# Retuned software-pipeline offsets in the attention phase (max-score lead, PV lag and the accumulator-copy point derived from it)

A Trainium2 kernel in raw Bass, reviewed for correctness before it was run.

## The reference

~~~python
import numpy as np
import jax
import jax.numpy as jnp
def _softmax(x, axis=-1):
    return jax.nn.softmax(x, axis=axis)
def _gelu(x):
    return jax.nn.gelu(x, approximate=True)
def _silu(x):
    return jax.nn.silu(x)
def _sigmoid(x):
    return jax.nn.sigmoid(x)
def _layernorm(x, axis=-1, eps=1e-05):
    m = jnp.mean(x, axis=axis, keepdims=True)
    v = jnp.var(x, axis=axis, keepdims=True)
    return (x - m) / jnp.sqrt(v + eps)
def _scatter_add(tgt, idx, src, axis=0):
    return tgt.at[idx].add(src)
def _segment_sum(src, seg, n):
    return jax.ops.segment_sum(src, seg, n)
kernel_name = 'mk_hybrid_d1_jaxref_r8_ca2995'
def setup_inputs(seed: int=0):
    np.random.seed(seed)
    _w = jnp.asarray
    def _L0_attn_a_setup():
        import jax, jax.numpy as jnp
        import numpy as np
        B, S, E = (8, 128, 128)
        H = 16
        D = E // H
        def _split_heads(t, b, s):
            return t.reshape(b, s, H, D).transpose(0, 2, 1, 3)
        key = jax.random.key(seed)
        ks = jax.random.split(key, 5)
        scale = 1.0 / np.sqrt(E)
        return {'x': jax.random.normal(ks[0], (B, S, E), dtype=jnp.float32), 'Wq': jax.random.normal(ks[1], (E, E), dtype=jnp.float32) * scale, 'Wk': jax.random.normal(ks[2], (E, E), dtype=jnp.float32) * scale, 'Wv': jax.random.normal(ks[3], (E, E), dtype=jnp.float32) * scale, 'Wo': jax.random.normal(ks[4], (E, E), dtype=jnp.float32) * scale}
    _L0_attn_a_in = _L0_attn_a_setup()
    def _L0_attn_b_setup():
        import jax, jax.numpy as jnp
        import numpy as np
        DIM = 128
        H = 16
        DH = DIM // H
        K = 4
        B = 8
        N = 256
        EPS = 1e-06
        def _depthwise_conv_silu(x, w, n):
            pad = K // 2
            y = jax.lax.conv_general_dilated(x.transpose(0, 2, 1), w, window_strides=(1,), padding=[(pad, pad)], dimension_numbers=('NCH', 'OIH', 'NCH'), feature_group_count=x.shape[-1])
            y = y[..., :n]
            return jax.nn.silu(y).transpose(0, 2, 1)
        def _l2norm(x):
            return x / (jnp.linalg.norm(x, axis=-1, keepdims=True) + EPS)
        def _forward(x, Wq, bq, Wk, bk, Wv, bv, Wa, ba, Wb, bb, conv_q, conv_k, conv_v, Wo, bo):
            b_, n_, c_ = x.shape
            q = _l2norm(_depthwise_conv_silu(jax.nn.silu(x @ Wq.T + bq), conv_q, n_))
            k = _l2norm(_depthwise_conv_silu(jax.nn.silu(x @ Wk.T + bk), conv_k, n_))
            v = _depthwise_conv_silu(jax.nn.silu(x @ Wv.T + bv), conv_v, n_)
            a = jax.nn.sigmoid(x @ Wa.T + ba)
            bgate = jax.nn.sigmoid(x @ Wb.T + bb)
            q = q.reshape(b_, n_, H, DH).transpose(1, 0, 2, 3)
            k = k.reshape(b_, n_, H, DH).transpose(1, 0, 2, 3)
            v = v.reshape(b_, n_, H, DH).transpose(1, 0, 2, 3)
            a = a.transpose(1, 0, 2)
            bgate = bgate.transpose(1, 0, 2)
            S0 = jnp.zeros((b_, H, DH, DH), x.dtype)
            def step(S, inp):
                qt, kt, vt, at, bt = inp
                at = at[..., None, None]
                bt = bt[..., None, None]
                Sk = jnp.einsum('bhde,bhe->bhd', S, kt)
                outer_Sk_k = Sk[..., :, None] * kt[..., None, :]
                outer_v_k = vt[..., :, None] * kt[..., None, :]
                S_new = at * S - at * bt * outer_Sk_k + bt * outer_v_k
                ot = jnp.einsum('bhd,bhde->bhe', qt, S_new)
                return (S_new, ot)
            _, O = jax.lax.scan(step, S0, (q, k, v, a, bgate))
            O = O.transpose(1, 0, 2, 3).reshape(b_, n_, c_)
            return O @ Wo.T + bo
        key = jax.random.key(seed)
        ks = jax.random.split(key, 16)
        s = 1.0 / np.sqrt(DIM)
        d = dict(x=jax.random.normal(ks[0], (B, N, DIM), jnp.float32), Wq=jax.random.normal(ks[1], (DIM, DIM), jnp.float32) * s, bq=jnp.zeros((DIM,), jnp.float32), Wk=jax.random.normal(ks[2], (DIM, DIM), jnp.float32) * s, bk=jnp.zeros((DIM,), jnp.float32), Wv=jax.random.normal(ks[3], (DIM, DIM), jnp.float32) * s, bv=jnp.zeros((DIM,), jnp.float32), Wa=jax.random.normal(ks[4], (H, DIM), jnp.float32) * s, ba=jnp.zeros((H,), jnp.float32), Wb=jax.random.normal(ks[5], (H, DIM), jnp.float32) * s, bb=jnp.zeros((H,), jnp.float32), conv_q=jax.random.normal(ks[6], (DIM, 1, K), jnp.float32) * 0.5, conv_k=jax.random.normal(ks[7], (DIM, 1, K), jnp.float32) * 0.5, conv_v=jax.random.normal(ks[8], (DIM, 1, K), jnp.float32) * 0.5, Wo=jax.random.normal(ks[9], (DIM, DIM), jnp.float32) * s, bo=jnp.zeros((DIM,), jnp.float32))
        return d
    _L0_attn_b_in = _L0_attn_b_setup()
    def _L0_ffn_setup():
        import jax, jax.numpy as jnp
        import numpy as np
        NUM_EXPERTS = 8
        TOP_K = 2
        key = jax.random.key(seed)
        k1, k2, k3, k4, k5 = jax.random.split(key, 5)
        B, S, H, F, E = (4, 128, 128, 256, NUM_EXPERTS)
        return {'hidden_states': jax.random.normal(k1, (B, S, H), dtype=jnp.float32), 'gate_w': jax.random.normal(k2, (H, E), dtype=jnp.float32) * 0.02, 'w1': jax.random.normal(k3, (E, H, F), dtype=jnp.float32) * 0.02, 'w2': jax.random.normal(k4, (E, F, H), dtype=jnp.float32) * 0.02, 'w3': jax.random.normal(k5, (E, H, F), dtype=jnp.float32) * 0.02}
    _L0_ffn_in = _L0_ffn_setup()
    _d = {'L0_attn_a_x': _L0_attn_a_in['x'], 'L0_attn_a_Wq': _L0_attn_a_in['Wq'], 'L0_attn_a_Wk': _L0_attn_a_in['Wk'], 'L0_attn_a_Wv': _L0_attn_a_in['Wv'], 'L0_attn_a_Wo': _L0_attn_a_in['Wo'], 'L0_attn_b_Wq': _L0_attn_b_in['Wq'], 'L0_attn_b_bq': _L0_attn_b_in['bq'], 'L0_attn_b_Wk': _L0_attn_b_in['Wk'], 'L0_attn_b_bk': _L0_attn_b_in['bk'], 'L0_attn_b_Wv': _L0_attn_b_in['Wv'], 'L0_attn_b_bv': _L0_attn_b_in['bv'], 'L0_attn_b_Wa': _L0_attn_b_in['Wa'], 'L0_attn_b_ba': _L0_attn_b_in['ba'], 'L0_attn_b_Wb': _L0_attn_b_in['Wb'], 'L0_attn_b_bb': _L0_attn_b_in['bb'], 'L0_attn_b_conv_q': _L0_attn_b_in['conv_q'], 'L0_attn_b_conv_k': _L0_attn_b_in['conv_k'], 'L0_attn_b_conv_v': _L0_attn_b_in['conv_v'], 'L0_attn_b_Wo': _L0_attn_b_in['Wo'], 'L0_attn_b_bo': _L0_attn_b_in['bo'], 'L0_ffn_gate_w': _L0_ffn_in['gate_w'], 'L0_ffn_w1': _L0_ffn_in['w1'], 'L0_ffn_w2': _L0_ffn_in['w2'], 'L0_ffn_w3': _L0_ffn_in['w3']}
    _x0 = _d['L0_attn_a_x']
    _d['L0_attn_a_x'] = jax.random.normal(jax.random.fold_in(jax.random.key(seed), 1), (4, 1024, 128), dtype=_x0.dtype)
    del _x0
    return _d
def reference(L0_attn_a_x, L0_attn_a_Wq, L0_attn_a_Wk, L0_attn_a_Wv, L0_attn_a_Wo, L0_attn_b_Wq, L0_attn_b_bq, L0_attn_b_Wk, L0_attn_b_bk, L0_attn_b_Wv, L0_attn_b_bv, L0_attn_b_Wa, L0_attn_b_ba, L0_attn_b_Wb, L0_attn_b_bb, L0_attn_b_conv_q, L0_attn_b_conv_k, L0_attn_b_conv_v, L0_attn_b_Wo, L0_attn_b_bo, L0_ffn_gate_w, L0_ffn_w1, L0_ffn_w2, L0_ffn_w3):
    def _L0_attn_a_ref(x, Wq, Wk, Wv, Wo):
        import jax, jax.numpy as jnp
        import numpy as np
        B, S, E = (8, 128, 128)
        H = 16
        D = E // H
        def _split_heads(t, b, s):
            return t.reshape(b, s, H, D).transpose(0, 2, 1, 3)
        b, s, e = x.shape
        q = _split_heads(x @ Wq.T, b, s)
        k = _split_heads(x @ Wk.T, b, s)
        v = _split_heads(x @ Wv.T, b, s)
        d = q.shape[-1]
        q_c = q - q.mean(axis=-1, keepdims=True)
        k_c = k - k.mean(axis=-1, keepdims=True)
        cov = jnp.einsum('bhqd,bhkd->bhqk', q_c, k_c) / d
        q_var = (q_c * q_c).sum(axis=-1, keepdims=True) / (d - 1)
        k_var = (k_c * k_c).sum(axis=-1, keepdims=True) / (d - 1)
        var = jnp.einsum('bhqo,bhko->bhqk', q_var, k_var) / d
        attn = jax.nn.softmax(cov + var, axis=-1)
        out = jnp.einsum('bhqk,bhkd->bhqd', attn, v)
        out = out.transpose(0, 2, 1, 3).reshape(b, s, e)
        return out @ Wo.T
    def _L0_attn_b_ref(x, Wq, bq, Wk, bk, Wv, bv, Wa, ba, Wb, bb, conv_q, conv_k, conv_v, Wo, bo):
        import jax, jax.numpy as jnp
        import numpy as np
        DIM = 128
        H = 16
        DH = DIM // H
        K = 4
        B = 8
        N = 256
        EPS = 1e-06
        def _depthwise_conv_silu(x, w, n):
            pad = K // 2
            y = jax.lax.conv_general_dilated(x.transpose(0, 2, 1), w, window_strides=(1,), padding=[(pad, pad)], dimension_numbers=('NCH', 'OIH', 'NCH'), feature_group_count=x.shape[-1])
            y = y[..., :n]
            return jax.nn.silu(y).transpose(0, 2, 1)
        def _l2norm(x):
            return x / (jnp.linalg.norm(x, axis=-1, keepdims=True) + EPS)
        def _forward(x, Wq, bq, Wk, bk, Wv, bv, Wa, ba, Wb, bb, conv_q, conv_k, conv_v, Wo, bo):
            b_, n_, c_ = x.shape
            q = _l2norm(_depthwise_conv_silu(jax.nn.silu(x @ Wq.T + bq), conv_q, n_))
            k = _l2norm(_depthwise_conv_silu(jax.nn.silu(x @ Wk.T + bk), conv_k, n_))
            v = _depthwise_conv_silu(jax.nn.silu(x @ Wv.T + bv), conv_v, n_)
            a = jax.nn.sigmoid(x @ Wa.T + ba)
            bgate = jax.nn.sigmoid(x @ Wb.T + bb)
            q = q.reshape(b_, n_, H, DH).transpose(1, 0, 2, 3)
            k = k.reshape(b_, n_, H, DH).transpose(1, 0, 2, 3)
            v = v.reshape(b_, n_, H, DH).transpose(1, 0, 2, 3)
            a = a.transpose(1, 0, 2)
            bgate = bgate.transpose(1, 0, 2)
            S0 = jnp.zeros((b_, H, DH, DH), x.dtype)
            def step(S, inp):
                qt, kt, vt, at, bt = inp
                at = at[..., None, None]
                bt = bt[..., None, None]
                Sk = jnp.einsum('bhde,bhe->bhd', S, kt)
                outer_Sk_k = Sk[..., :, None] * kt[..., None, :]
                outer_v_k = vt[..., :, None] * kt[..., None, :]
                S_new = at * S - at * bt * outer_Sk_k + bt * outer_v_k
                ot = jnp.einsum('bhd,bhde->bhe', qt, S_new)
                return (S_new, ot)
            _, O = jax.lax.scan(step, S0, (q, k, v, a, bgate))
            O = O.transpose(1, 0, 2, 3).reshape(b_, n_, c_)
            return O @ Wo.T + bo
        return _forward(x, Wq, bq, Wk, bk, Wv, bv, Wa, ba, Wb, bb, conv_q, conv_k, conv_v, Wo, bo)
    def _L0_ffn_ref(hidden_states, gate_w, w1, w2, w3):
        import jax, jax.numpy as jnp
        import numpy as np
        NUM_EXPERTS = 8
        TOP_K = 2
        B, S, H = hidden_states.shape
        E = w1.shape[0]
        x = hidden_states.reshape(-1, H)
        m = x.shape[0]
        router_logits = x @ gate_w
        probs = jax.nn.softmax(router_logits, axis=-1)
        top_w, top_i = jax.lax.top_k(probs, TOP_K)
        top_w = top_w / jnp.sum(top_w, axis=-1, keepdims=True)
        route = jnp.zeros((m, E), dtype=x.dtype)
        route = route.at[jnp.arange(m)[:, None], top_i].set(top_w)
        out = jnp.zeros_like(x)
        for e in range(E):
            h = jax.nn.silu(x @ w1[e]) * (x @ w3[e])
            out = out + route[:, e:e + 1] * (h @ w2[e])
        return out.reshape(B, S, H)
    x = L0_attn_a_x
    x = x + _L0_attn_a_ref(_layernorm(x, axis=-1), L0_attn_a_Wq, L0_attn_a_Wk, L0_attn_a_Wv, L0_attn_a_Wo)
    x = x + _L0_ffn_ref(_layernorm(x, axis=-1), L0_ffn_gate_w, L0_ffn_w1, L0_ffn_w2, L0_ffn_w3)
    x = x + _L0_attn_b_ref(_layernorm(x, axis=-1), L0_attn_b_Wq, L0_attn_b_bq, L0_attn_b_Wk, L0_attn_b_bk, L0_attn_b_Wv, L0_attn_b_bv, L0_attn_b_Wa, L0_attn_b_ba, L0_attn_b_Wb, L0_attn_b_bb, L0_attn_b_conv_q, L0_attn_b_conv_k, L0_attn_b_conv_v, L0_attn_b_Wo, L0_attn_b_bo)
    x = x + _L0_ffn_ref(_layernorm(x, axis=-1), L0_ffn_gate_w, L0_ffn_w1, L0_ffn_w2, L0_ffn_w3)
    return x
_drawn_inputs = setup_inputs
def setup_inputs(seed=0):
    import zlib
    import numpy as np
    out = dict(_drawn_inputs(seed))
    spreads = {'L0_attn_b_bq': (0.0, 0.8),
     'L0_attn_b_bk': (0.0, 0.8),
     'L0_attn_b_bv': (0.0, 0.8),
     'L0_attn_b_ba': (0.0, 0.8),
     'L0_attn_b_bb': (0.0, 0.8),
     'L0_attn_b_bo': (0.0, 0.36)}
    factors = {'L0_attn_b_Wq': 8.0,
     'L0_attn_b_Wk': 8.0,
     'L0_attn_b_Wv': 8.0,
     'L0_attn_b_Wa': 8.0,
     'L0_attn_b_Wb': 8.0,
     'L0_attn_b_conv_q': 8.0,
     'L0_attn_b_conv_k': 8.0,
     'L0_attn_b_conv_v': 8.0,
     'L0_attn_b_Wo': 8.0,
     'L0_ffn_gate_w': 5.683,
     'L0_ffn_w1': 4.95,
     'L0_ffn_w2': 4.93,
     'L0_ffn_w3': 4.926}
    for name, (base, spread) in spreads.items():
        noise = np.random.default_rng([zlib.crc32(name.encode()), seed]).standard_normal(out[name].shape)
        drawn = base * np.exp(spread * noise) if base else spread * noise
        out[name] = jnp.asarray(drawn.astype(out[name].dtype))
    for name, factor in factors.items():
        out[name] = (out[name] * factor).astype(out[name].dtype)
    return out
~~~

## The kernel before

This version passed the check below.

Parts that the change does not touch are left out, as marked.

~~~python
from contextlib import ExitStack
import concourse.bass as bass
from concourse import mybir
F32 = mybir.dt.float32
BF16 = mybir.dt.bfloat16
ALU = mybir.AluOpType
ACT = mybir.ActivationFunctionType
AX = mybir.AxisListType
P = 128
H = 16
D = P // H
B = 4
S = 1024
N = B * S
NT = N // P
TB = S // P
CH = 512
NC_ = N // CH
CT = CH // P
LN_EPS = 1e-5
L2_EPS = 1e-6
NPART = 3
K1 = D + 1
R_ALL = NPART * NPART * K1
R_MAX = 96
R_END = R_MAX + NPART
GH = 4
NQ = H // GH
E, F = 8, 256
MF = F // P
VW = D + 1
# ... lines 32 to 50 left out
class Mem:
    def __init__(self, nc, ctx, phase):
        self.nc, self.ctx, self.phase, self.used = nc, ctx, phase, []
    def sb(self, name, shape, dt=F32):
        return self.ctx.enter_context(self.nc.sbuf_tensor(f"{self.phase}_{name}", shape, dt))
    def ps(self, name, shape, dt=F32):
        return self.ctx.enter_context(self.nc.psum_tensor(f"{self.phase}_{name}", shape, dt))
    def sem(self, name):
        s = self.ctx.enter_context(self.nc.semaphore(f"{self.phase}_{name}"))
# ... lines 60 to 157 left out
                                         headmean[:, :, :].unsqueeze(3).to_broadcast([P, 2, H, D]), ALU.subtract))
            for b in range(B):
                dve.wait_ge(s_x[b], 16)
                for t in range(TB):
                    bn_stats_of(nc, g, b * TB + t)
            dve.tensor_scalar(g.wT[:, 0, :], g.wT[:, 0, :], 1.0 / D, None, ALU.mult)
def bn_stats_of(nc, g, tile):
    if isinstance(tile, int):
        return nc.vector.bn_stats(g.stats[:, tile, :], g.x[:, tile, :])
    one = bass.ds(tile, 1)
    return nc.vector.bn_stats(g.stats[:, one, :].rearrange("p o s -> p (o s)"),
                              g.x[:, one, :].rearrange("p o c -> p (o c)"))
def layer_norm_scales(nc, g, phase):
    with ExitStack() as ctx:
        m = Mem(nc, ctx, phase)
        msum = m.sb("msum", [P, NT])
        mdiff = m.sb("mdiff", [P, NT])
        m2 = m.sb("m2", [P, NT])
        var = m.sb("var", [P, NT])
        std = m.sb("std", [P, NT])
        eps = m.sb("eps", [P, 1])
        s_eps = m.sem("eps")
        s_chain = m.sem("chain")
        s_var = m.sem("var")
        s_std = m.sem("std")
        s_rstd = m.sem("rstd")
        block = m.block()
        @block.vector
        def _(dve):
            dve.memset(eps[:, :], LN_EPS).then_inc(s_eps, 1)
            chain = Count(dve, s_chain)
            stats = g.stats
            dve.tensor_tensor(msum[:, :], stats[:, :, 1], stats[:, :, 4], ALU.add)
            chain.done(dve.tensor_tensor(mdiff[:, :], stats[:, :, 1], stats[:, :, 4], ALU.subtract))
            dve.tensor_tensor(m2[:, :], stats[:, :, 2], stats[:, :, 5], ALU.add)
            chain.done(dve.scalar_tensor_tensor(out=var[:, :], in0=mdiff[:, :], scalar=0.25 * P,
                                                in1=mdiff[:, :], op0=ALU.mult, op1=ALU.mult))
            dve.tensor_tensor(var[:, :], var[:, :], m2[:, :], ALU.add).then_inc(s_var, 1)
            dve.wait_ge(s_std, 1)
            dve.reciprocal(g.rstd[:, :], std[:, :]).then_inc(s_rstd, 1)
            dve.wait_ge(s_rstd, 1)
            dve.scalar_tensor_tensor(out=g.nmr[:, :], in0=msum[:, :], scalar=-0.5, in1=g.rstd[:, :],
                                     op0=ALU.mult, op1=ALU.mult)
        @block.scalar
        def _(act):
            act.wait_ge(s_eps, 1)
            act.wait_ge(s_var, 1)
            act.activation(std[:, :], var[:, :], ACT.Sqrt, bias=eps[:, :], scale=1.0 / P).then_inc(s_std, 1)
def project_qkv(nc, g, scr):
    with ExitStack() as ctx:
        m = Mem(nc, ctx, "qkv")
        xn = m.sb("xn", [P, 2, CT, P])
        xnT = m.sb("xnT", [P, 2, CH])
        parts = [m.sb(f"parts_{w}", [P, 2, NPART, CH], BF16) for w in "qk"]
        square = [m.sb(f"square_{w}", [P, 2, CH]) for w in "qk"]
        rest = [m.sb(f"rest_{w}", [P, 2, CH]) for w in "qk"]
        vparts = m.sb("vparts", [48, 2, NPART, CH], BF16)
        vrest = m.sb("vrest", [48, 2, CH])
        ps_x = m.ps("ps_x", [P, CH])
        ps_qk = [[m.ps(f"ps_{w}{p}", [P, CH]) for p in range(2)] for w in "qk"]
        ps_v = m.ps("ps_v", [P, CH])
        ps_var = m.ps("ps_var", [P, CH])
        s_xn = m.sems("xn", 2)
        s_turn = m.sems("turned", 2)
        s_xnT = m.sems("xnT", 2)
        s_proj = [m.sems(f"proj_{w}", 2) for w in "qk"]
        s_v = m.sems("v", 2)
        s_vout = m.sems("v_out", 2)
        s_sq = [m.sems(f"square_{w}", 2) for w in "qk"]
        s_p1 = [m.sems(f"part1_{w}", 2) for w in "qk"]
        s_r = [m.sems(f"rest_{w}", 2) for w in "qk"]
        s_p2 = [m.sems(f"part2_{w}", 2) for w in "qk"]
        s_p3 = [m.sems(f"part3_{w}", 2) for w in "qk"]
        s_var = m.sems("var", 2)
        s_v1 = m.sems("vpart1_", 2)
        s_vr = m.sems("vrest", 2)
        s_v2 = m.sems("vpart2_", 2)
        s_v3 = m.sems("vpart3_", 2)
        s_out = m.sems("stored", 2)
        s_ones = m.sem("ones")
        NDMA = 4
        block = m.block()
        @block.gpsimd
        def _(pool):
            pool.memset(g.v1[:, :, :, D:VW], 1.0).then_inc(s_ones, 1)
            n = 1
            for op in (*g.q_op, *g.k_op):
                pool.wait_ge(s_ones, n)
                pool.memset(op[64:P, :, :].bitcast(mybir.dt.uint32), 0).then_inc(s_ones, 1)
                n += 1
            for op in g.k_op:
                pool.wait_ge(s_ones, n)
                pool.memset(op[R_MAX:R_END, :, :], 1.0).then_inc(s_ones, 1)
                n += 1
        @block.scalar
        def _(act):
            def normalise(i, p):
                wait_used(act, s_turn[p], i)
                for t in range(CT):
                    tile = (2 * i + p) * CT + t
                    ins = act.activation(xn[:, p, t, :], g.x[:, bass.ds(tile, 1), :], ACT.Identity,
                                         bias=g.nmr[:, bass.ds(tile, 1)], scale=g.rstd[:, bass.ds(tile, 1)])
                ins.then_inc(s_xn[p], 1)
            normalise(0, 0)
            def body(i, last):
                for p in range(2):
                    if not (last and p == 1):
                        normalise(i + p, 1 - p)
                    wait_used(act, s_out[p], 16 * NDMA * i)
                    for w in range(2):
                        act.wait_ge(s_proj[w][p], i + 1)
                        wait_used(act, s_var[p], i)
                        act.activation(square[w][:, p, :], ps_qk[w][p][:, :], ACT.Square).then_inc(s_sq[w][p], 1)
                        act.activation(parts[w][:, p, 0, :], ps_qk[w][p][:, :], ACT.Copy).then_inc(s_p1[w][p], 1)
                    for w in range(2):
                        act.wait_ge(s_r[w][p], i + 1)
                        act.activation(parts[w][:, p, 1, :], rest[w][:, p, :], ACT.Copy).then_inc(s_p2[w][p], 1)
                    act.wait_ge(s_var[p], i + 1)
                    act.activation(vparts[:, p, 0, :], ps_var[0:48, :], ACT.Copy).then_inc(s_v1[p], 1)
                    act.wait_ge(s_vr[p], i + 1)
                    act.activation(vparts[:, p, 1, :], vrest[:, p, :], ACT.Copy).then_inc(s_v2[p], 1)
            chunk_pairs(act, body)
        @block.tensor
        def _(pe):
            def turn(i, p):
                pe.wait_ge(s_xn[p], i + 1)
                wait_used(pe, s_xnT[1 - p], i + p)
                for t in range(CT):
                    mm = pe.transpose(ps_x[:, t * P:(t + 1) * P], xn[:, p, t, :], g.ident[:, :])
                mm.then_inc(s_turn[p], 1)
            turn(0, 0)
            def body(i, last):
                for p in range(2):
                    pe.wait_ge(s_xnT[p], i + 1)
                    for w in range(2):
                        wait_used(pe, s_r[w][p], i)
                        pe.matmul(ps_qk[w][p][:, :], g.wT[:, w, :], xnT[:, p, :], start=True,
                                  stop=True).then_inc(s_proj[w][p], 1)
                    wait_used(pe, s_vout[1 - p], i + p)
                    for t in range(CT):
                        mm = pe.matmul(ps_v[:, t * P:(t + 1) * P], xnT[:, p, t * P:(t + 1) * P], g.wT[:, 2, :],
                                       start=True, stop=True)
                    mm.then_inc(s_v[p], 1)
                    if not (last and p == 1):
                        turn(i + p, 1 - p)
                    wait_used(pe, s_vr[1 - p], i + p)
                    for w in range(2):
                        pe.wait_ge(s_sq[w][p], i + 1)
                        mm = pe.matmul(ps_var[0:48, :], g.varsel[:, w, :], square[w][:, p, :],
                                       start=(w == 0), stop=(w == 1))
                    mm.then_inc(s_var[p], 1)
            chunk_pairs(pe, body)
        @block.vector
        def _(dve):
            def take_turned(i, p):
                dve.wait_ge(s_turn[p], i + 1)
                wait_used(dve, s_v[p], i)
                dve.tensor_copy(xnT[:, p, :], ps_x[:, :]).then_inc(s_xnT[p], 1)
            dve.wait_ge(s_ones, 1)
            take_turned(0, 0)
            def body(i, last):
                for p in range(2):
                    for w in range(2):
                        dve.wait_ge(s_p1[w][p], i + 1)
                        dve.tensor_tensor(rest[w][:, p, :], ps_qk[w][p][:, :], parts[w][:, p, 0, :],
                                          ALU.subtract).then_inc(s_r[w][p], 1)
                    if not (last and p == 1):
                        take_turned(i + p, 1 - p)
                    dve.wait_ge(s_v[p], i + 1)
                    for t in range(CT):
                        ins = dve.tensor_copy(g.v1[:, bass.ds((2 * i + p) * CT + t, 1), :, 0:D],
                                              ps_v[:, t * P:(t + 1) * P].rearrange("p (h d) -> p h d", h=H))
                    ins.then_inc(s_vout[p], 1)
                    for w in range(2):
                        dve.wait_ge(s_p2[w][p], i + 1)
                        dve.tensor_tensor(parts[w][:, p, 2, :], rest[w][:, p, :], parts[w][:, p, 1, :],
                                          ALU.subtract).then_inc(s_p3[w][p], 1)
                    dve.wait_ge(s_v1[p], i + 1)
                    dve.tensor_tensor(vrest[:, p, :], ps_var[0:48, :], vparts[:, p, 0, :],
                                      ALU.subtract).then_inc(s_vr[p], 1)
                    dve.wait_ge(s_v2[p], i + 1)
                    dve.tensor_tensor(vparts[:, p, 2, :], vrest[:, p, :], vparts[:, p, 1, :],
                                      ALU.subtract).then_inc(s_v3[p], 1)
            chunk_pairs(dve, body)
        @block.sync
        def _(sp):
            def body(i):
                for p in range(2):
                    at = (2 * i + p) * CH
                    for w in range(2):
                        sp.wait_ge(s_p3[w][p], i + 1)
                        sp.dma_start(scr.terms[w][:, 0:D, :, bass.ds(at, CH)].rearrange("i d h t -> (d h) i t"),
                                     parts[w][:, p, :, :]).then_inc(s_out[p], 16)
                    sp.wait_ge(s_v3[p], i + 1)
                    for w in range(2):
                        sp.dma_start(scr.terms[w][:, D, :, bass.ds(at, CH)].rearrange("i h t -> h i t"),
                                     vparts[32 * w:32 * w + H, p, :, :]).then_inc(s_out[p], 16)
            repeat(sp, NC_ // 2, body)
            for p in range(2):
                sp.wait_ge(s_out[p], 16 * NDMA * (NC_ // 2))
LEAD = 10
PV_LAG = 3
COPY_AT = 2 * PV_LAG + 1
PROBS = 16
STEPS = GH * TB
def attend(nc, g, scr):
    with ExitStack() as ctx:
        m = Mem(nc, ctx, "att")
        q_op, k_op = g.q_op, g.k_op
        probs = m.sb("probs", [P, PROBS, CH])
        vq = m.sb("vq", [P, 2, TB, 64])
        negmax = m.sb("negmax", [P, 2, STEPS])
        nm_rows = m.sb("nm_rows", [STEPS, P])
        nm_rest = m.sb("nm_rest", [STEPS, P])
        nm_parts = m.sb("nm_parts", [STEPS, 2, NPART, P], BF16)
        acc_sb = m.sb("acc_sb", [P, 2, CH])
        rsum = m.sb("rsum", [P, 2, CT, GH])
        ps_max = m.ps("ps_max", [P, 2, S])
        ps_prob = m.ps("ps_prob", [P, 2, CH])
        ps_acc = m.ps("ps_acc", [P, CH])
        ps_misc = m.ps("ps_misc", [P, CH])
        comb = ps_misc[:, P:P + CT * GH * VW].rearrange("p (t g r) -> p t g r", t=CT, g=GH)
        s_clear = m.sem("cleared")
        s_load = m.sems("loaded", NQ)
        s_scored = m.sem("scored")
        s_maxed = m.sem("maxed")
        s_nmT = m.sem("negmax_turned")
        s_nmch = m.sem("negmax_chain")
        s_nmp = m.sem("negmax_parts")
        s_nmrow = m.sem("negmax_rows")
        s_prob = m.sem("prob_scored")
        s_exp = m.sem("exped")
        s_vq = m.sem("v_staged")
        s_pv = m.sem("pv")
        s_acc = m.sem("acc_copied")
        s_comb = m.sem("combined")
        s_rsum = m.sem("rsum")
        s_misc = m.sem("misc_read")
        last_b = B - 1
        def batches(eng, body):
            body(0, True, False)
            with eng.Fori(1, last_b) as b:
                body(b, False, False)
            body(last_b, False, True)
        def prev(b, s):
            return (b, s - 1) if s else (b - 1, NQ - 1)
        def nxt(b, s, k):
            return (b, s + k) if s + k < NQ else (b + 1, s + k - NQ)
        block = m.block()
        @block.gpsimd
        def _(pool):
            pool.memset(vq[:, :, :, :], 0.0).then_inc(s_clear, 1)
            pool.wait_ge(s_clear, 1)
            def body(b, first, last):
                for s in range(NQ):
                    if not (first and s == 0):
                        pool.wait_ge(s_vq, NQ * b + s)
                    if not (first and s < 2):
                        pool.wait_ge(s_pv, 4 * TB * (NQ * b + s - 1))
                    pool.tensor_copy(vq[:, s % 2, :, 0:GH * VW],
                                     g.v1[:, bass.ds(b * TB, TB), s * GH:(s + 1) * GH, :].rearrange(
                                         "p t g r -> p t (g r)")).then_inc(s_vq, 1)
            batches(pool, body)
        @block.sync
        def _(sp):
            def load(b, s):
                heads = slice(s * GH, (s + 1) * GH)
                tok = bass.ds(b * S, S)
                for i in range(NPART):
                    row = i * NPART * K1
                    sp.dma_start(k_op[s][row:row + NPART * K1, :, :],
                                 scr.terms[1][:, :, heads, tok].rearrange("j d h t -> (j d) h t")
                                 ).then_inc(s_load[s], 16)
                    for j in range(NPART):
                        sp.dma_start(q_op[s][row + j * K1:row + (j + 1) * K1, :, :],
                                     scr.terms[0][i, :, heads, tok]).then_inc(s_load[s], 16)
            def max_rows(u, s):
                sp.wait_ge(s_nmp, u + 1)
                for i in range(NPART):
                    sp.dma_start(q_op[s][R_MAX + i:R_MAX + i + 1, :, :].rearrange("o g t -> o (g t)"),
                                 nm_parts[:, s % 2, i, :]).then_inc(s_nmrow, 16)
            for s in range(NQ):
                load(0, s)
            max_rows(0, 0)
            def body(b, first, last):
                for s in range(NQ):
                    if not (last and s == NQ - 1):
                        max_rows(NQ * b + s + 1, (s + 1) % NQ)
                    if not last:
                        sp.wait_ge(s_prob, 2 * STEPS * (NQ * b + s + 1))
                        load(b + 1, s)
            batches(sp, body)
        LOADS = 16 * (NPART + NPART * NPART)
        @block.tensor
        def _(pe):
            def scores_for_max(b, s, a, k):
                u = NQ * b + s
                if k == 0:
                    if a == 0:
                        pe.wait_ge(s_load[s], LOADS * (b + 1))
                    if not (isinstance(b, int) and b == 0 and s == 0 and a < 2):
                        pe.wait_ge(s_maxed, STEPS * u + a - 1)
                h, qt = a // TB, a % TB
                mm = pe.matmul(ps_max[:, a % 2, k * CH:(k + 1) * CH], q_op[s][0:R_ALL, h, qt * P:(qt + 1) * P],
                               k_op[s][0:R_ALL, h, k * CH:(k + 1) * CH], start=True, stop=True)
                if k == 1:
                    mm.then_inc(s_scored, 1)
            def scores_for_prob(b, s, j):
                u = NQ * b + s
                half, kt, h = j // STEPS, j % STEPS // GH, j % GH
                if j == 0:
                    pe.wait_ge(s_nmrow, 16 * NPART * (u + 1))
                if not (isinstance(b, int) and b == 0 and s == 0 and j < 2):
                    pe.wait_ge(s_exp, 2 * STEPS * u + j - 1)
                pe.matmul(ps_prob[:, j % 2, :], k_op[s][0:R_END, h, kt * P:(kt + 1) * P],
                          q_op[s][0:R_END, h, half * CH:(half + 1) * CH], start=True,
                          stop=True).then_inc(s_prob, 1)
            def pv(b, s, v, part):
                u = NQ * b + s
                half, kt = v // TB, v % TB
                cols = slice(part * CH // 2, (part + 1) * CH // 2)
                if part == 0:
                    pe.wait_ge(s_exp, 2 * STEPS * u + GH * (v + 1))
                    if v == 0:
                        pe.wait_ge(s_vq, u + 1)
                    if kt == 0 and not (isinstance(b, int) and b == 0 and s == 0 and half == 0):
                        pe.wait_ge(s_acc, 2 * u + half)
                for h in range(GH):
                    mm = pe.matmul(ps_acc[32 * h:32 * h + 32, cols], vq[:, s % 2, kt, VW * h:VW * h + 32],
                                   probs[:, (GH * v + h) % PROBS, cols], start=(kt == 0 and part == 0),
                                   stop=(kt == TB - 1 and part == 1))
                mm.then_inc(s_pv, 1)
            def combine(b, s, half, last=False):
                u = NQ * b + s
                pe.wait_ge(s_acc, 2 * u + half + 1)
                pe.wait_ge(s_misc, 3 * u + 1 + 2 * half - last)
                for t in range(CT):
                    mm = pe.matmul(comb[:, t], acc_sb[:, half, t * P:(t + 1) * P],
                                   g.ident[:, :].rearrange("p (g r) -> p g r", g=GH)[:, :, 0:VW],
                                   start=True, stop=True)
                mm.then_inc(s_comb, 1)
            def turn_max(b, s):
                u = NQ * b + s
                pe.wait_ge(s_maxed, STEPS * (u + 1))
                if not (isinstance(b, int) and b == 0 and s == 0):
                    pe.wait_ge(s_misc, 3 * u - 1)
                pe.transpose(ps_misc[0:STEPS, 0:P], negmax[:, s % 2, :], g.ident[:, :]).then_inc(s_nmT, 1)
            for a in range(STEPS):
                for k in range(2):
                    scores_for_max(0, 0, a, k)
            turn_max(0, 0)
            for a in range(LEAD):
                for k in range(2):
                    scores_for_max(0, 1, a, k)
            def body(b, first, last):
                for s in range(NQ):
                    for i in range(STEPS):
                        a = i + LEAD
                        k, a = (1, a) if a < STEPS else (2, a - STEPS)
                        for half in range(2):
                            if not (last and s + k >= NQ):
                                scores_for_max(*nxt(b, s, k), a, half)
                            scores_for_prob(b, s, 2 * i + half)
                        w = i - PV_LAG
                        for w in (w - 1, w) if w % (2 * TB) == 1 else () if w % (2 * TB) == 0 else (w,):
                            if w >= 0:
                                pv(b, s, w // 2, w % 2)
                            elif not (first and s == 0):
                                pv(*prev(b, s), (w + STEPS) // 2, w % 2)
                        if i == PV_LAG + 1 and not (first and s == 0):
                            combine(*prev(b, s), 1)
                        if i == STEPS // 2 + PV_LAG + 1:
                            combine(b, s, 0)
                        if i == STEPS - LEAD + 1 and not (last and s == NQ - 1):
                            turn_max(*nxt(b, s, 1))
            batches(pe, body)
            for w in range(STEPS - PV_LAG, STEPS):
                pv(last_b, NQ - 1, w // 2, w % 2)
            combine(last_b, NQ - 1, 1, last=True)
        @block.scalar
        def _(act):
            def copy_acc(b, s, half, part):
                u = NQ * b + s
                if part == 0:
                    act.wait_ge(s_pv, 4 * TB * u + 2 * TB * (half + 1))
                    if not (isinstance(b, int) and b == 0 and s == 0):
                        act.wait_ge(s_comb, 2 * u + half - 1)
                cols = slice(part * CH // 2, (part + 1) * CH // 2)
                ins = act.activation(acc_sb[:, half, cols], ps_acc[:, cols], ACT.Copy)
                if part == 1:
                    ins.then_inc(s_acc, 1)
            def body(b, first, last):
                for s in range(NQ):
                    u = NQ * b + s
                    for j in range(2 * STEPS):
                        if COPY_AT <= j <= COPY_AT + 1 and not (first and s == 0):
                            copy_acc(*prev(b, s), 1, j - COPY_AT)
                        if STEPS + COPY_AT <= j <= STEPS + COPY_AT + 1:
                            copy_acc(b, s, 0, j - STEPS - COPY_AT)
                        act.wait_ge(s_prob, 2 * STEPS * u + j + 1)
                        if j % GH == 0 and not (first and s == 0 and j < PROBS):
                            act.wait_ge(s_pv, 4 * TB * u + 2 * ((j - PROBS) // GH + 1))
# ... lines 560 to 564 left out
        def _(dve):
# ... lines 566 to 601 left out
            split_max(0, 0)
            for a in range(LEAD):
                reduce_max(0, 1, a)
            def body(b, first, last):
                for s in range(NQ):
                    for i in range(STEPS):
                        a = i + LEAD
                        k, a = (1, a) if a < STEPS else (2, a - STEPS)
                        if not (last and s + k >= NQ):
                            reduce_max(*nxt(b, s, k), a)
                        if i == PV_LAG + 3 and not (first and s == 0):
                            normalise(*prev(b, s), 1)
                        if i == STEPS // 2 + PV_LAG + 3:
                            normalise(b, s, 0)
                        if i == STEPS - LEAD + 2 and not (last and s == NQ - 1):
                            split_max(*nxt(b, s, 1))
            batches(dve, body)
# ... lines 619 to 672 left out
def moe(nc, g, ins, phase, norm_next):
    with ExitStack() as ctx:
# ... lines 675 to 707 left out
        ROUTE = 14
# ... lines 709 to 889 left out
K = 4
LEFT = K // 2
def project_conv(nc, g, scr, sumsq):
    with ExitStack() as ctx:
        m = Mem(nc, ctx, "conv")
        HB = S // CH
        UNITS = 3 * HB
# ... lines 897 to 1101 left out
L = 8
TH = S // 2
LB = TH // L
R = D // 2
W = P
WB = W // L
NW = S // W
def solve_and_scan(nc, g, scr, q, k_chan, a_chan):
    with ExitStack() as ctx:
        m = Mem(nc, ctx, "solve")
        k = m.sb("k", [P, D, TH])
        X = m.sb("X", [P, 2 * D, TH])
# ... lines 1114 to 1117 left out
        M = M_and_windows[:, :].rearrange("p (t c i) -> p t c i", t=L, c=LB)
# ... lines 1119 to 1143 left out
        HALF = P // 2
        LOADS = 2 * 4
        STEP = 4
# ... lines 1147 to 1453 left out
def store(nc, out, x, name):
    with nc.semaphore(name) as s_out, nc.Block() as block:
# ... lines 1456 to 1459 left out
def build(nc, ins, out, stop=None):
    g, scr = Shared(), Shared()
    scr.terms = [nc.dram_tensor(f"terms_{w}", (NPART, K1, H, N), BF16, kind="Internal").ap() for w in "qk"]
    scr.qkv = [nc.dram_tensor(f"delta_{w}", (P, N), F32, kind="Internal").ap() for w in "qkv"]
    scr.ab = nc.dram_tensor("delta_ab", (2, H, N), F32, kind="Internal").ap()
    scr.k_scale = nc.dram_tensor("delta_k_scale", (N,), F32, kind="Internal").ap()
    scr.k = nc.dram_tensor("delta_k_normed", (P, N), F32, kind="Internal").ap()
    scr.u = nc.dram_tensor("delta_u", (P, N), F32, kind="Internal").ap()
# ... lines 1468 to 1523 left out
_INS = ["a_x", "a_Wq", "a_Wk", "a_Wv", "a_Wo", "b_Wq", "b_bq", "b_Wk", "b_bk", "b_Wv", "b_bv", "b_Wa", "b_ba",
        "b_Wb", "b_bb", "b_conv_q", "b_conv_k", "b_conv_v", "b_Wo", "b_bo", "f_gate_w", "f_w1", "f_w2", "f_w3"]
_LAYERS = {"a": "L0_attn_a_", "b": "L0_attn_b_", "f": "L0_ffn_"}
def kernel(**inputs):
# ... lines 1528 to 1532 left out
    for name in _INS:
        a = np.ascontiguousarray(inputs[_LAYERS[name[0]] + name[2:]])
        arrays[f"in_{name}"] = a
        ins[name] = nc.dram_tensor(f"in_{name}", a.shape, mybir.dt.from_np(a.dtype), kind="ExternalInput").ap()
    out = nc.dram_tensor("out_x", (B, S, P), F32, kind="ExternalOutput").ap()
# ... lines 1538 to 1541 left out
~~~

## The change

The attention phase is a software pipeline. Max-scores for a later head group run `LEAD` steps ahead of the probability scores, and the probability-times-V matmuls trail them by `PV_LAG` steps. The change shortens the lead from 10 to 8 and lengthens the lag from 3 to 4, and `COPY_AT` follows the lag from 7 to 9. The aim is to rebalance the TensorE, ScalarE and VectorE streams, giving each exp more time before its PV matmul, without changing any arithmetic.

~~~diff
--- before.py
+++ after.py
@@ -354,10 +354,10 @@
                                      vparts[32 * w:32 * w + H, p, :, :]).then_inc(s_out[p], 16)
             repeat(sp, NC_ // 2, body)
             for p in range(2):
                 sp.wait_ge(s_out[p], 16 * NDMA * (NC_ // 2))
-LEAD = 10
-PV_LAG = 3
+LEAD = 8
+PV_LAG = 4
 COPY_AT = 2 * PV_LAG + 1
 PROBS = 16
 STEPS = GH * TB
 def attend(nc, g, scr):
~~~

## The check

The check is the build for the chip, then a run in the instruction-level simulator with its race detector on. The run must end, and the outputs must be finite and agree with the reference within bounds. The ways it can end:

A. it passes
B. a data race: two accesses to the same memory (SBUF, PSUM or DRAM) that nothing orders, a PSUM bank conflict among them
C. a semaphore race: a wait that different increments can meet, or an increment or clear that is not ordered with a wait and can change what the wait sees
D. deadlock or hang: instructions wait on each other for ever, whether the build finds the cycle, the simulator stops, or the run times out
E. NaN or inf turns up in an output or on the way
F. wrong values: finite, but they differ from the reference by more than the check allows
G. a read of memory that was never written or still holds another tile's data, or an access out of bounds
H. the build refuses the kernel: no space, an operand or instruction that the hardware rules do not allow, or a check of the builder such as low-precision accumulation
I. the chip stops the program with an error

## The review, before the run

The constants only move operations within each engine's program order; every wait count is written in units, not in steps. The risks are therefore a cyclic wait, a missed or doubled trip, and an ordering that held only because of the old positions. Take u = NQ*b+s, STEPS = 32, PROBS = 16.

**PV trips.** `w = i - PV_LAG` now runs from -4 to 27.
- Steps i = 0..3 give the previous unit's w = 28..31, since (w+32)//2 is 14, 14, 15, 15 and w%2 is 0, 1, 0, 1.
- i = 4 gives nothing, i = 5 gives w = 0 and 1, i = 20 gives nothing, and i = 21 gives 16 and 17.
- The tail `range(STEPS - PV_LAG, STEPS)` adds 28..31. Each unit makes 32 increments of `s_pv`, matching `4 * TB * u`.
- Parts stay in order, so the `start` at kt = 0, part 0 still comes before part 1 in the bank.

**`ps_acc`, PE against ACT.**
- The second-half copy of the previous unit sits at j = 9, 10 and waits for `s_pv` 32u, met at PE i = 3. That step's prob scores need only exp count 6.
- PE at i = 5 needs exp count 10 for j = 11, then `s_acc` 2u. ACT supplies it at j = 10, after exp 9, whose score was issued at i = 4.
- The first-half copy at j = 41, 42 needs 32u+16 (PE i = 19). PE at i = 21 needs exp count 42, then `s_acc` 2u+1, which ACT gives before exp 42. No cycle.

**`probs` ring.** Exp j (a multiple of 4) needs the PV at i = j/2 - 3. PE has then issued scores only to j-5 and waited only for exp j-7. There is no cycle, and a slot is overwritten only after both parts have read it.

**`ps_misc`, PE against DVE.**
- PE order is combine(u-1,1) at i = 5, combine(u,0) at 21, `turn_max`(u+1) at 25. DVE order is normalise at 7, normalise at 23, `split_max` at 26. Both sequences match the old ones.
- `s_misc` therefore still reaches 3u after split(u) for u ≥ 1, 3u+1 after normalise(u-1,1), and 3u+2 after normalise(u,0).
- The waits 3u, 3u+1 and 3u+2 (`3 * u - 1` for the next unit) name those events. The final combine waits for 47, which is normalise(15,0).

**Max scores.**
- Both prologues use `range(LEAD)`, so 8 rows lead. Then i = 0..23 covers a = 8..31, and i = 24..31 covers a = 0..7 of the unit after.
- `turn_max` at i = 25 follows a = 1, which already waited for all 32 maxima; in the last batch its own `s_maxed` wait covers this.
- DVE's split at i = 26 follows row a = 2, which PE issues at i = 26. PE waits there for row a = 0 (DVE i = 24), so nothing circles.

**`negmax`.** Unit u+2 reuses u's half from DVE step 24 of unit u. The split that waited for u's transpose ran in unit u-1.

**`nm_parts` and the max rows.**
- split(u+2) waits on a transpose that PE issues after `s_nmrow` 48(u+2), so the DMAs reading u's parts have ended.
- max_rows(u+1) starts after step 25 of unit u, so its increments cannot satisfy unit u's wait at j = 0. The later split leaves about 6 steps instead of 8 to hide the DMA, which risks a stall only.

**Loads, `vq`, `acc_sb`.** These have explicit waits (`s_prob` 64(u+1), `s_pv` 32(u-1), `s_comb` 2u+half-1), independent of both constants.

**Space and numerics.** Allocation and banks are unchanged: 4 + 2 + 1 + 1 PSUM banks. Accumulation order is unchanged, so the values should be too.

**Least trust.** The DVE helpers `reduce_max`, `split_max` and `normalise`, and the ACT and DVE tails, are not shown. A hard-coded position there would matter. The visible callers all derive their steps from the two names, and DVE keeps its order of normalise, normalise, split.

Chances: A 94%, B 2%, C 0.5%, D 2%, E 0.3%, F 0.6%, G 0.3%, H 0.2%, I 0.1%.

Forecast: A

## The result

The version passed the check.

## An earlier try

An earlier version of this change deadlocked:

~~~text
DeadlockException: Deadlock detected!
simulate(): machine quiescent with 55 timeline(s) still parked — deadlock:
  core 0 I-1037: parked on SemWait { wait: SyncWait { sync_type: semaphore, id: 179, ant_name: Some("att_pv"), wait_mode: sem_ge_imm, wait_value: Some(32), wait_reg: None }, receive_overhead_ns: 35 }
  core 0 I-1039: parked on DeviceAcquire { device: Engine { engine: Pool, component: WAIT_STAGE }, role: OTHER, parts: DeviceParts { mask: 65535, mode: 0 } }
  core 0 I-1171: parked on SemWait { wait: SyncWait { sync_type: semaphore, id: 174, ant_name: Some("att_negmax_parts"), wait_mode: sem_ge_imm, wait_value: Some(2), wait_reg: None }, receive_overhead_ns: 0 }
  core 0 I-1781: parked on DeviceAcquire { device: Engine { engine: PE, component: WAIT_STAGE }, role: OTHER, parts: DeviceParts { mask: 65535, mode: 0 } }
  core 0 I-1781: parked on SemWait { wait: SyncWait { sync_type: semaphore, id: 183, ant_name: Some("att_misc_read"), wait_mode: sem_ge_imm, wait_value: Some(2), wait_reg: None }, receive_overhead_ns: 29 }
  core 0 I-1783: parked on DeviceAcquire { device: Engine { engine: PE, component: WAIT_STAGE }, role: OTHER, parts: DeviceParts { mask: 65535, mode: 0 } }
[cut]
~~~

From that version to this one:

~~~diff
--- before.py
+++ after.py
@@ -349,20 +349,20 @@
                         sp.dma_start(scr.terms[w][:, 0:D, :, bass.ds(at, CH)].rearrange("i d h t -> (d h) i t"),
                                      parts[w][:, p, :, :]).then_inc(s_out[p], 16)
                     sp.wait_ge(s_v3[p], i + 1)
                     for w in range(2):
                         sp.dma_start(scr.terms[w][:, D, :, bass.ds(at, CH)].rearrange("i h t -> h i t"),
                                      vparts[32 * w:32 * w + H, p, :, :]).then_inc(s_out[p], 16)
             repeat(sp, NC_ // 2, body)
             for p in range(2):
                 sp.wait_ge(s_out[p], 16 * NDMA * (NC_ // 2))
-LEAD = 12
-PV_LAG = 3
+LEAD = 8
+PV_LAG = 4
 COPY_AT = 2 * PV_LAG + 1
 PROBS = 16
 STEPS = GH * TB
 def attend(nc, g, scr):
     with ExitStack() as ctx:
         m = Mem(nc, ctx, "att")
         q_op, k_op = g.q_op, g.k_op
         probs = m.sb("probs", [P, PROBS, CH])
         vq = m.sb("vq", [P, 2, TB, 64])
~~~

## Why

The place that decides this change is the hand-over of `ps_misc` between TensorE and VectorE. The earlier try, which differs only in the two constants, stopped there.

**The waiter in the earlier try (`LEAD = 12`, `PV_LAG = 3`).**
- The trace shows PE parked on `att_misc_read` with value 2. `combine` waits for `3 * u + 1 + 2 * half - last`, which is 1 or 3 for u = 0 and 4 or more afterwards. Only `pe.wait_ge(s_misc, 3 * u - 1)` in `turn_max` gives 2, with u = 1.
- That call stands under `if i == STEPS - LEAD + 1`, so it runs in batch 0, s = 0, at i = 21.

**The holder.**
- The counts require `s_misc` to reach 2 at the normalisation of unit 0's first half. VectorE calls it under `if i == STEPS // 2 + PV_LAG + 3`, which is i = 22.
- In step 22 VectorE first calls `reduce_max` for a = 34 - 32 = 2 of unit 2. TensorE issues the scores for that row at its own i = 22, one step after the parked `turn_max`.
- So TensorE at 21 waits for VectorE's step 22, and VectorE at 22 waits for TensorE's step 22.
- The other parked waits fit. `att_negmax_parts` value 2 is `max_rows` for u = 1, which needs the split that follows on VectorE. TensorE stopped at i = 21 has made 19 `s_pv` increments, short of 32.

**Why 8 and 4 hold.**
- `turn_max` is now at i = 25 and the first-half normalise at VectorE step 23. The row reduced in step 23 is a = 31 of the next unit, whose scores TensorE issues at i = 23. `combine(b, s, 0)` runs at i = 21. VectorE can therefore reach the normalise while TensorE is parked at 25.
- The condition for this hand-over is 16 + PV_LAG + 3 ≤ 32 - LEAD + 1, or LEAD + PV_LAG ≤ 14. Equality still works in code order, because a step's scores precede its `turn_max`; a sum of 14 was not run.
- The three runs fit: 10 + 3 = 13 passed, 12 + 3 = 15 deadlocked, 8 + 4 = 12 passed.

**`ps_acc`.** `copy_acc` of the previous unit sits at j = 9 and 10 and needs all 32 PV increments, complete at TensorE i = 3. The overwriting PV at i = 5 waits for `s_acc`. TensorE's prob scores in that step need only exp 9, which ACT finishes before the second copy part.

**`probs` ring.** Exp j waits for the PV at i = j/2 - 7 + PV_LAG, now j/2 - 3. By then TensorE has needed only exp j - 15 + 2·PV_LAG = j - 7. By this count the ring stays acyclic up to a lag of 7; only lags of 3 and 4 were run.

**Trip counts.** The tail `range(STEPS - PV_LAG, STEPS)` supplies w = 28..31, matching the four deferred trips, so every unit makes 32 increments.

**What is not settled.** The bodies of `reduce_max`, `split_max` and `normalise` are in lines left out, and the printed trace is cut before any line that names VectorE. VectorE's side of the cycle is therefore inferred from call order and counts. No run varied `PV_LAG` alone.

## On a chip

Nothing shown was run on a chip, so whether the new offsets make the phase faster is open. The Trainium skill's page "PSUM — Partial Sum Buffer" says the chip does not arbitrate when two engines access the same bank and 32-partition quadrant at once, and raises an error instead. In the code shown, reuse of `ps_misc` and `ps_acc` across engines rests on semaphore waits, not on step distances.

## The review in hindsight

The forecast was right, and the numbers it needed are in the review: `turn_max` at i = 25 on TensorE, normalise at 23 on VectorE.

The argument drawn from them has a real gap. It closes `ps_misc` with "Both sequences match the old ones" and by naming the event behind each wait. The deadlocked version has the same sequences. TensorE does combine, combine, `turn_max` at 4, 20 and 21. VectorE does normalise, normalise, split at 6, 22 and 22, with normalise first in code. That argument would have passed `LEAD = 12` as well.

The missing step was to ask whether VectorE can reach its normalise while TensorE is parked in `turn_max`, given the `reduce_max` that stands before it in the same step. The review made this kind of check for the split ("nothing circles") but not for the normalise that `turn_max` waits on. Comparing the two `if i ==` lines gives LEAD + PV_LAG ≤ 14 and shows the new pair has two steps to spare.

The `ps_acc` and `probs` checks were done properly, with numbers.

## What to carry to other kernels

When pipeline offsets change, keeping each engine's own order of operations is not enough. For every cross-engine wait, write the waiter's step and the holder's step as formulas in the offsets, and include what the holder's engine must finish before it in the same step. Here that gives an inequality on the sum of two constants that the code nowhere states: sums of 12 and 13 passed and 15 deadlocked. Derive such limits before retuning either constant.
